# A change to a kernel

A Trainium2 kernel in Tile. Each change is traced through the code before it is run; then its result is given, and at the end why.

## The inputs

From the reference program:

~~~python
kernel_name = 'mk_prb_d1_jaxref_r2_013e1a'
_drawn_inputs = setup_inputs
def setup_inputs(seed: int=0):
    np.random.seed(seed)
    _w = jnp.asarray
    def _L0_attn_setup():
        import jax, jax.numpy as jnp
        import numpy as np
        H = 2048
        D = H // 4
        key = jax.random.key(seed)
        k1, k2, k3, k4, k5 = jax.random.split(key, 5)
        x = jax.random.normal(k1, (4, 2048, H), dtype=jnp.float32)
        s_in = 1.0 / np.sqrt(H)
        Wqkv = jax.random.normal(k2, (H, 3 * D), dtype=jnp.float32) * s_in
        bqkv = jax.random.normal(k3, (3 * D,), dtype=jnp.float32) * 0.01
        Wo = jax.random.normal(k4, (D, H), dtype=jnp.float32) * (1.0 / np.sqrt(D))
        bo = jax.random.normal(k5, (H,), dtype=jnp.float32) * 0.01
        return {'x': x, 'Wqkv': Wqkv, 'bqkv': bqkv, 'Wo': Wo, 'bo': bo}
    _L0_attn_in = _L0_attn_setup()
    def _L0_ffn_setup():
        import jax, jax.numpy as jnp
        import numpy as np
        IN_F = 2048
        OUT_F = 2048
        RANK = 8
        NUM_EXPERTS = 64
        TOP_K = 16
        ROUTER_DIM = 16
        ALPHA = 32
        SCALING = ALPHA / TOP_K
        BOTTLENECK = NUM_EXPERTS * RANK
        key = jax.random.key(seed)
        ks = jax.random.split(key, 5)
        x = jax.random.normal(ks[0], (4, 2048, IN_F), dtype=jnp.float32)
        bound_a = float(np.sqrt(6.0 / IN_F))
        A_w = jax.random.uniform(ks[1], (BOTTLENECK, IN_F), jnp.float32, -bound_a, bound_a)
        B_w = jax.random.normal(ks[2], (OUT_F, BOTTLENECK), dtype=jnp.float32) * 0.02
        Wq_w = jax.random.normal(ks[3], (ROUTER_DIM, IN_F), dtype=jnp.float32) * 0.02
        keys = jax.random.normal(ks[4], (NUM_EXPERTS, ROUTER_DIM), dtype=jnp.float32) * 0.01
        return {'x': x, 'A_w': A_w, 'B_w': B_w, 'Wq_w': Wq_w, 'keys': keys}
    _L0_ffn_in = _L0_ffn_setup()
    _d = {'L0_attn_x': _L0_attn_in['x'], 'L0_attn_Wqkv': _L0_attn_in['Wqkv'], 'L0_attn_bqkv': _L0_attn_in['bqkv'], 'L0_attn_Wo': _L0_attn_in['Wo'], 'L0_attn_bo': _L0_attn_in['bo'], 'L0_ffn_A_w': _L0_ffn_in['A_w'], 'L0_ffn_B_w': _L0_ffn_in['B_w'], 'L0_ffn_Wq_w': _L0_ffn_in['Wq_w'], 'L0_ffn_keys': _L0_ffn_in['keys']}
    _x0 = _d['L0_attn_x']
    _d['L0_attn_x'] = jax.random.normal(jax.random.fold_in(jax.random.key(seed), 1), (2, 2048, 2048), dtype=_x0.dtype)
    del _x0
    return _d
def setup_inputs(seed=0):
    import zlib
    import numpy as np
    out = dict(_drawn_inputs(seed))
    spreads = {}
    factors = {'L0_attn_bqkv': 5.802, 'L0_attn_bo': 5.737}
    for name, (base, spread) in spreads.items():
        noise = np.random.default_rng([zlib.crc32(name.encode()), seed]).standard_normal(out[name].shape)
        drawn = base * np.exp(spread * noise) if base else spread * noise
        out[name] = jnp.asarray(drawn.astype(out[name].dtype))
    for name, factor in factors.items():
        out[name] = (out[name] * factor).astype(out[name].dtype)
    return out
~~~

## The kernel

This version passes the check below. Parts that the changes do not touch are left out, as marked.

~~~python
from contextlib import ExitStack
import concourse.bass as bass
import concourse.tile as tile
from concourse import mybir
from concourse.masks import make_identity
from concourse._compat import with_exitstack
F32 = mybir.dt.float32
FR = mybir.dt.float32r
AF = mybir.ActivationFunctionType
ALU = mybir.AluOpType
AX = mybir.AxisListType
PSUM = bass.MemoryType.PSUM
# ... lines 13 to 16 left out
D = 512
ND = D // P
# ... lines 19 to 30 left out
class Ring:
    def __init__(self, pool, *tags):
        self.pool, self.tags, self.n = pool, tags, 0
    def __call__(self, shape, dtype, name):
        t = self.tags[self.n % len(self.tags)]
        self.n += 1
        n = 1
        for k in shape[1:]:
            n *= k
        whole = self.pool.tile([shape[0], n], dtype, name=name, tag=t, bufs=1)
        flat = whole[:, :n]
        if len(shape) == 2:
            return flat
        axes = [f"a{j}" for j in range(len(shape) - 1)]
        sizes = dict(zip(axes[1:], shape[2:]))
        return flat.rearrange(f"p ({' '.join(axes)}) -> p {' '.join(axes)}", **sizes)
PASSES = ((1, 0), (0, 1), (0, 0))
@with_exitstack
def attn_ffn_kernel(ctx: ExitStack, tc, x, xT, wq, wv, wob, bqk, bv, bo, keysT, out):
# ... lines 50 to 53 left out
    BPB = SEQ // T
# ... lines 55 to 58 left out
    const = ctx.enter_context(tc.tile_pool(name="const", bufs=1))
    sb = ctx.enter_context(tc.tile_pool(name="sb", bufs=1))
    psum = ctx.enter_context(tc.tile_pool(name="psum", bufs=1, space=PSUM))
    def big(*js):
        return Ring(sb, *(f"B{j}" for j in js))
    def wide(*js):
        return Ring(sb, *(f"G{j}" for j in js))
    def half(*js):
        return Ring(sb, *(f"H{j}" for j in js))
    def mid(*js):
        return Ring(sb, *(f"h{j}" for j in js))
    order = [(f"B{j}", 1024) for j in range(37)] + [(f"G{j}", 17 * 64) for j in range(10)]
    order += [(f"h{j}", 9 * 64) for j in range(4)] + [(f"H{j}", 512) for j in range(9)]
    for tag, words in order:
        sb.tile([P, words], F32, name=f"slot{tag}", tag=tag, bufs=1)
# ... lines 74 to 82 left out
    def behind(*keys):
        ctx_ = ExitStack()
        for k in keys:
            ctx_.enter_context(tc.issue_after(last[k].ins))
        return ctx_
# ... lines 88 to 91 left out
    def product(ps, st, mv, first, end):
        for n, (a_, b_) in enumerate(PASSES):
            last["pe"] = nc.tensor.matmul(
                ps, st(a_), mv(b_), start=first and n == 0, stop=end and n == 2
# ... lines 96 to 100 left out
    kp_d = [
        [dram.tile([P, 2, 2, 2, P], F32, name=f"kp_d{kb}_{n}") for n in range(7)] for kb in range(NB)
    ]
    v_d = [scratch(f"v_d{i}_", NT) for i in range(NB)]
    oz_d = [dram.tile([2, ND, P, T], F32, name=f"oz_d{i}") for i in range(NB)]
    sq_d = [[dram.tile([P, HC * P], F32, name=f"sq_d{k}_{fp}") for fp in range(NFP)] for k in range(4)]
    sv_d = [[dram.tile([P, HC // 2, VH], F32, name=f"sv_d{k}_{g}") for g in range(2)] for k in range(4)]
    tw_d = [[dram.tile([P, 2, 2, T], F32, name=f"tw_d{p}_{kk}") for kk in range(ND)] for p in range(2)]
# ... lines 109 to 117 left out
    r_xh = big(*range(22))
    r_xs = big(22, 23, 24)
    r_mb = big(25, 26)
    r_ev = big(27, 28, 29)
    r_xc = Ring(sb, "H7", "H8", "B30", "B31")
    r_wu = Ring(sb, "B34", "B35", "G8", "G9", "B36", "B32", "B33")
    r_wh = wide(0, 1, 2, 3, 4, 5, 6, 7)
    r_ws = mid(0, 1, 2, 3)
# ... lines 126 to 130 left out
    bv_sb = const.tile([P, ND], F32, name="bv_sb")
    kblk = const.tile([P, NT, NE], F32, name="kblk")
    bqk_sb = const.tile([P, 2 * ND], F32, name="bqk_sb")
# ... lines 134 to 143 left out
    def row_stats(mv, xs, parts, st):
        for xt in xs:
            for h in range(xt.shape[1] // 512):
                nc.vector.bn_stats(st[:, parts, :], xt[:, h * 512 : (h + 1) * 512])
                parts += 1
        if parts == 4:
            nc.vector.bn_aggr(mv, st)
        return parts
    def stats_steps(i, r, cols, out):
        v, tiles = {}, {}
        per = C // cols
        def load(k):
            if k < NT * per:
# ... lines 157 to 159 left out
                with behind("hi"):
                    nc.scalar.dma_start(tiles[k], x[r0 : r0 + P, c * cols : (c + 1) * cols])
        def rows(k):
            t, c = divmod(k, per)
            if k == 0:
                v["mv"] = const.tile([P, NT, 2], F32, name="mv", bufs=2)
                for n in range(len(r.tags) - 2):
                    load(n)
            if c == 0:
                v["st"] = const.tile([P, 4, 6], F32, name="st6", bufs=2)
                v["parts"] = 0
            load(k + len(r.tags) - 2)
            v["parts"] = row_stats(v["mv"][:, t, :], [tiles[k]], v["parts"], v["st"])
# ... lines 173 to 203 left out
    def weights(src, shape, eng=None, queue=None):
        ws = r_ws([P, *shape], F32, "ws")
        issued = (queue or nc.sync).dma_start(ws, src)
        if queue is None:
            last["sp"] = issued
# ... lines 209 to 214 left out
        at = 0 if h == 0 else VH - RD
# ... lines 216 to 233 left out
    def values(i, xn, steps):
        qr = router_in()
        for h in range(2):
            ps = [acc() for t in range(NT)]
            for c2 in range(NCH // 2):
                with behind(*(["ev"] if h == 1 and c2 else [])):
# ... lines 240 to 248 left out
                if h == 1:
                    with behind("sp", "pe", "dve"):
                        steps[c2]()
            flush()
            for t in range(NT):
                values_out(i, t, h, r_ev, qr, ps[t])
        return qr
    def first_block():
        xs0 = [r_xs, r_xs, r_xs] + [big(j) for j in range(16, 21)]
# ... lines 258 to 261 left out
        def load(t, cols):
# ... lines 263 to 270 left out
        def normal(t):
            st = const.tile([P, 4, 6], F32, name="st6", bufs=2)
            row_stats(mv[:, t, :], rows[t], 0, st)
# ... lines 274 to 286 left out
        def turn(t, g0=0, g1=NCH // 4):
            sl = slice(t * P, (t + 1) * P)
            for g in range(g0, g1):
# ... lines 290 to 294 left out
                for part in range(2):
                    for j in range(4):
                        hi, lo = (xn[4 * g + j][:, a, sl] for a in range(2))
                        pj = pt[:, j * P : (j + 1) * P]
                        if part == 0:
# ... lines 300 to 318 left out
        load(0, 512)
# ... lines 320 to 322 left out
        def pieces(n):
            with behind("row", "nm", "mul"):
# ... lines 325 to 330 left out
        load(1, 1024)
        ps = [acc() for t in range(NT)]
        for t in range(NT):
            if t + 1 < NT:
                with behind("row"):
                    normal(t + 1)
            if t == 0:
                pieces(6)
                load(2, 1024)
            for c2 in range(N2):
                if t + 1 < NT and c2 == 2:
                    scale(t + 1)
                if t == 0 and c2 == 4:
                    pieces(N2)
                    load(3, 1024)
                    constants()
                if t + 1 < NT and c2 == 6:
                    with behind("pe"):
# ... lines 349 to 351 left out
        for t in range(NT):
            values_out(0, t, 0, r_ev, qr, ps[t])
# ... lines 354 to 359 left out
        for t in range(NT):
            values_out(0, t, 1, r_ev, qr, ps[t])
# ... lines 362 to 415 left out
    def feature_out(i, f, ps, gx, u=None):
        kind, n = divmod(f, ND)
        if kind < 2:
            ev = r_ev([P, T], F32, "ev")
# ... lines 420 to 425 left out
        else:
            zt = r_ev([P, T], F32, "zt")
# ... lines 428 to 433 left out
    def ftile(i, f, xn, gx, then=None):
        ps = acc()
        kind, dc = divmod(f, ND)
        fh, n = divmod(dc, 2)
        whole = []
        for ch in range(2):
            w = r_wu([P, HC, P], F32, "wu")
            last["sp"] = nc.sync.dma_start(w.rearrange("p k f -> p (k f)"), wq[fh, ch, 2 * kind + n])
# ... lines 442 to 456 left out
    def four_sums(w00, w01, w10, w11, dst):
# ... lines 458 to 462 left out
        with behind("store"):
            for k, w in enumerate((w11, w00, w10, w01)):
# ... lines 465 to 477 left out
    PHASES = ("P1", "P2", "P6", "P5", "P3", "P7", "P4")
    WHERE = {"P1": (0, 0), "P2": (0, 1), "P4": (1, 1), "P5": 0, "P6": 1, "P7": 2, "P3": 3}
    GROUPS = ((10, 11, 12, 13), (16, 17, 18, 19), (20, 21, 0, 1), (2, 3, 4, 5))
    T_SLOTS = (14, 15, 30, 31, 22, 23, 24, 36, 34, 35, 32, 33)
    PAIRS = range(1, NB // 2)
    NCP = HC // 2
    xg, tsp, gfs, stat_steps = {}, {}, {}, {}
    ITEMS = {
        ph: ["V", *range(NFP)] if ph in ("P2", "P3") else [*range(NFP), "V"] for ph in PHASES
# ... lines 487 to 492 left out
    def fetch(n):
# ... lines 494 to 504 left out
        last["sp"] = nc.sync.dma_start(ws, src)
# ... lines 506 to 509 left out
    def x_steps(j, ch, a):
        n = 2 * ch + a
        at = {0: 0, 2: 1, 1: 2, 3: 3}[n]
        group = GROUPS[at if j % 2 else 3 - at]
        def load(cp):
            t = big(group[cp])([P, 2, T], F32, "xq")
# ... lines 516 to 519 left out
            )
            xg[j, ch, a, cp] = t
        def norm(cp):
            t, mb = xg[j, ch, a, cp], mbs[2 * j + a]
            nc.vector.tensor_tensor(t, t, mb[:, 0:1, :].to_broadcast([P, 2, T]), ALU.subtract)
            nc.vector.tensor_tensor(t, t, mb[:, 1:2, :].to_broadcast([P, 2, T]), ALU.mult)
        return (
            [lambda cp=cp: load(cp) for cp in range(NCP)],
            [lambda cp=cp: norm(cp) for cp in range(NCP)],
        )
    def split_steps(j, ph, ch, a):
        def one(cp):
            t = xg[j, ch, a, cp]
            hi, lo = (r_t([P, 2, T], FR, "t") for k in range(2))
            split_hi(hi, t)
            split_lo(lo, t, hi)
            tsp[j, ph, cp] = hi, lo
        return [lambda cp=cp: one(cp) for cp in range(NCP)]
    def sum_steps(j, eng, to, x0, x1, op):
        def one(cp):
            eng.tensor_tensor(xg[(j, *to, cp)], xg[(j, *x0, cp)], xg[(j, *x1, cp)], op)
        return [lambda cp=cp: one(cp) for cp in range(NCP)]
    def mixed(*lists):
        n = max(map(len, lists))
        return [
            st for k in range(n) for ls in lists
            for st in ls[k * len(ls) // n : (k + 1) * len(ls) // n]
        ]
    def beside(j, ph):
        b00, b01, b10, b11 = (0, 0), (0, 1), (1, 0), (1, 1)
        more = j + 1 in PAIRS
        s0, s1 = stat_steps.get(2 * j + 2), stat_steps.get(2 * j + 3)
        if ph == "P1":
            t3 = sum_steps(j, nc.vector, b01, b11, b01, ALU.subtract)
            n10, n01, n11 = x_steps(j, *b10), x_steps(j, *b01), x_steps(j, *b11)
            if j > PAIRS[0]:
                return [], mixed(split_steps(j, "P2", *b10), n01[1], n11[1], t3)
            return (
                [n10[0], n01[0], n11[0]],
                mixed(n10[1], split_steps(j, "P2", *b10)) + mixed(n01[1], n11[1]),
            )
        if ph == "P2":
            t3 = sum_steps(j, nc.vector, b01, b11, b01, ALU.subtract) if j == PAIRS[0] else []
            return [], mixed(
                t3, sum_steps(j, nc.vector, b00, b01, b00, ALU.add), split_steps(j, "P6", *b00)
            )
        if ph == "P6":
# ... lines 567 to 600 stand in the diff
        i0, i1 = 2 * j, 2 * j + 1
        if it == "V":
            t_of = [(t, p[:, :VH]) for t, p in enumerate(ps)]
            X_, Y_ = XV, YV
            if ph == "P1":
                X_[j] = r_xv([P, NT, VH], F32, "xv")
            if ph == "P5":
                Y_[j] = [r_yv([P, 2, VH], F32, "yv") for k in range(2)]
            x_at = lambda t: X_[j][:, t, :]
            y_at = lambda t: Y_[j][t // 2][:, t % 2, :]
        else:
            t_of = [(it, ps)]
            if ph == "P1" and it % 2 == 0:
                XU[j, it // 2] = r_xu([P, 2, T], F32, "xu")
            if ph == "P5" and it % 2 == 0:
                g = GROUPS[0 if j % 2 else 3]
                YU[j, it // 2] = big(g[it // 2])([P, 2, T], F32, "yu")
            x_at = lambda f: XU[j, f // 2][:, f % 2, :]
            y_at = lambda f: YU[j, f // 2][:, f % 2, :]
        def result(i, h, n, p, u):
            if it == "V":
                values_out(i, n, h, r_vs, qr, p, u)
            else:
                feature_out(i, ND * (n // 2) + 2 * h + n % 2, p, gx, u)
        if it == "V" and ph in ("P2", "P3"):
            for n, p in t_of:
                u = x_at(n) if ph == "P2" else y_at(n)
                nc.vector.tensor_tensor(qr[:, n, :RD], p[:, :RD], u[:, :RD], ALU.add)
        for n, p in t_of:
            if ph == "P1":
                nc.scalar.copy(x_at(n), p)
            elif ph == "P2":
                result(i0, 0, n, p, x_at(n))
            elif ph == "P6":
                nc.vector.tensor_tensor(x_at(n), x_at(n), p, ALU.add)
            elif ph == "P5":
                nc.vector.tensor_tensor(y_at(n), x_at(n), p, ALU.add)
            elif ph == "P3":
                result(i1, 0, n, p, y_at(n))
            elif ph == "P7":
                result(i1, 1, n, p, y_at(n))
                nc.vector.tensor_tensor(x_at(n), x_at(n), p, ALU.add)
            else:
                result(i0, 1, n, p, x_at(n))
    def phase(j, ph, n):
        loads, steps = beside(j, ph)
        if not loads or callable(loads[0]):
            loads = [loads]
        ops = [tsp[j, ph, cp] for cp in range(NCP)]
        qr, gx = None, {}
        i = 2 * j + (ph in ("P3", "P7"))
        for m, it in enumerate(ITEMS[ph]):
            with behind("sp"):
                for st in loads.pop(0) if loads else []:
                    st()
            ps = [acc() for t in range(NT)] if it == "V" else acc()
            for g in range(2 if it == "V" else 1):
                w = ready.pop(n)
                n += 1
                if it != "V":
                    for c in range(HC):
                        product(
                            ps, lambda a: w[a][:, c * P : (c + 1) * P],
                            lambda b: ops[c // 2][b][:, c % 2, :], c == 0, c == HC - 1,
                        )
                else:
                    for cc in range(HC // 2):
                        c = g * HC // 2 + cc
                        for t in range(NT):
                            sl = slice(t * P, (t + 1) * P)
                            product(
                                ps[t][:, :VH], lambda a: ops[c // 2][a][:, c % 2, sl],
                                lambda b: w[b][:, cc, :], c == 0, c == HC - 1,
                            )
                fetch(n + 1)
            flush()
            if it == "V" and ph in ("P2", "P3"):
                qr = router_in()
            if it == NFP - 2:
                if qr is not None:
                    with behind("pe"):
                        gfs[i] = gates(i, wk)
                h = ph in ("P7", "P4")
                gx = {2 * h + k: gate(gfs[i], 2 * h + k) for k in range(2)} if ph in ("P2", "P3", "P7", "P4") else {}
            phase_out(j, ph, it, ps, qr, gx)
            if qr is not None and it in (0, 1):
                with behind("pe"):
                    if it == 0:
                        qT = router(qr)
                    else:
                        wk = choose(qT)
            for st in steps[m * len(steps) // 7 : (m + 1) * len(steps) // 7]:
                with behind("sp", "pe", "dve"):
                    st()
        return n
# ... lines 696 to 702 stand in the diff
        def load():
            for h in range(2):
                v[h] = ks["R"]([P, T], F32, "kr")
                nc.sync.dma_start(v[h], k_d[kb][h][:, d, :])
        def quad(a, h):
            return v[h].rearrange("p (m a k) -> p a m k", m=2, a=2)[:, a]
        def out():
            if "out" in v:
                nc.sync.dma_start(*v.pop("out"))
        def one(step):
            a00, a01, a10, a11 = (quad(a, h) for a in range(2) for h in range(2))
            tt = nc.vector.tensor_tensor
            out()
            src = {"P1": a00, "P2": a01, "P4": a11, "P5": a11, "P7": a10, "P6": a00, "P3": a01}[step]
            if step == "P5":
                tt(a11, a10, a11, ALU.add)
            if step == "P7":
                tt(a10, a00, a10, ALU.subtract)
            if step == "P6":
                tt(a00, a11, a00, ALU.subtract)
            if step == "P3":
                tt(a01, a01, a00, ALU.subtract)
            st = ks["st"]([P, 2, 2, P], FR, "kst")
            split_hi(st[:, :, 0, :], src)
# ... lines 727 to 734 stand in the diff
            def load():
                for h in range(2):
                    for t in range(2):
                        v[h, t] = ring([P, T], F32, "qs")
                        nc.sync.dma_start(v[h, t], q_d[2 * j + t][h][:, d, :])
            def sums():
                tt(v[1, 1], v[1, 1], v[0, 1], ALU.subtract)
                tt(v[0, 1], v[0, 1], v[0, 0], ALU.subtract)
                tt(v[0, 0], v[1, 1], v[0, 0], ALU.add)
                tt(v[1, 0], v[1, 0], v[0, 0], ALU.subtract)
            def out():
# ... lines 746 to 752 stand in the diff
        if ORDER[n] in ("P4", "P5", "P6", "P7"):
            src = qs_d[j][{"P5": 0, "P6": 1, "P7": 2, "P4": 3}[ORDER[n]]]
        hi, lo = (r_qt([P, 2, T], FR, "qt") for k in range(2))
        nc.sync.dma_start(raw(lo), src)
        qop[j, n] = hi, lo
    def query_split(j, n):
        hi, lo = qop[j, n]
        split_hi(hi, raw(lo))
        split_lo(lo, raw(lo), hi)
    def query_ready(j, n):
        if n + 1 < 7:
            query_load(j, n + 1)
        query_split(j, n)
    def key_load(i):
        if 2 * i >= NPAIR * NKS * 7:
            return
        t = r_kt([P, 2, 2, 2, P], FR, "kt")
        for o in range(2):
            st, n = divmod(2 * i + o, 7)
            j, m = divmod(st, NKS)
            kb = j // 2 * BPB + m // 2
            last["sp"] = nc.sync.dma_start(raw(t[:, o]), kp_d[kb][n][:, m % 2])
            kop[2 * i + o] = t[:, o]
    xn, qr = first_block()
    tile_of = lambda fp, fh: ND * (fp // 2) + 2 * fh + fp % 2
    for i in range(2):
        if i:
            s2 = stats_steps(2, r_xs, 1024, mbs)
            qr = values(i, xn, s2)
        nxt, gx, held, vsum = None, {}, {}, None
        pairs = [(0, True), (1, False), (2, True), (3, False), (4, True), (5, False)]
        if i:
            pairs = [(1, True), (0, False), (3, True), (2, False), (5, True), (4, False)]
        order = [(fp, fh, summed) for fp, summed in pairs for fh in range(2)]
        todo = {}
        if i == 0:
            s1 = stats_steps(1, r_xs, 1024, mbs)
            todo = {3 + k: s1[2 * k : 2 * k + 2] for k in range(4)}
            todo |= {7: s1[8:9], 8: s1[9:]}
        else:
            s3, q = stats_steps(3, r_xs, 1024, mbs), x_steps(1, 0, 0)
            todo = {1 + k: s3[2 * k : 2 * k + 2] for k in range(4)}
            todo |= {0: s2[8:9], 5: s3[8:9] + q[1][:1], 6: s3[9:] + q[1][1:2], 7: q[1][2:]}
            todo[1] = s2[9:] + todo[1]
            todo[3] = q[0] + todo[3]
        for k, (fp, fh, summed) in enumerate(order):
            f = tile_of(fp, fh)
            with behind("pe"):
                if k == 1:
                    qT = router(qr)
                if k == 2:
                    wk = choose(qT)
                if k == 4:
                    gf = gates(i, wk)
            if f >= 2 * ND:
                gx[f - 2 * ND] = gate(gf, f - 2 * ND)
            with behind("sp", "pe", "store"):
                for st in todo.get(k, []):
                    st()
            if k == 3 * ND - 1 and i == 0:
                nxt = norm(1, mbs[1])
            if k == 8 and i:
                r_t = big(*T_SLOTS)
            if (i, k) in ((0, 6), (1, 2), (1, 6), (1, 10)):
                m = 0 if i == 0 else 1 + k // 4
                vsum = m, value_sums_in(m)
            held[fh] = ftile(i, f, xn, gx)
            if k >= 8 and i:
                split_steps(1, "P1", 0, 0)[k - 8]()
            if fh == 1 and summed:
                flat = lambda w: w.rearrange("p k f -> p (k f)")
                four_sums(*(flat(w) for w in held[0] + held[1]), lambda n: sq_d[n][fp])
            if fh == 1 and vsum:
                value_sums(*vsum)
                vsum = None
        xn = nxt
    r_ph = wide(0, 1, 2, 3, 4, 5)
    r_pw = wide(8, 9, 7)
    r_xr = half(6, 7, 8)
    r_xu = big(6, 7, 8)
    r_xv = wide(6)
    r_yv = mid(2, 3)
    r_vs = mid(0, 1)
    r_ev = big(27, 28, 29, 9)
    fetch(0)
    fetch(1)
    n = 0
    for b in range(4, NB):
        stat_steps[b] = stats_steps(b, r_xr, 512, mbs)
    for j in PAIRS:
        for ph in PHASES:
            if j == PAIRS[-1] and ph == "P4":
# ... lines 845 to 850 stand in the diff
    r_M = half(0, 1)
    r_mt = half(2)
    r_mq = half(3)
    r_mbc = half(4, 5)
    r_L = half(6)
    r_rl = half(7)
    r_ot = half(8)
    r_oo = mid(0, 1, 2)
    r_ll = mid(3)
# ... lines 860 to 866 stand in the diff
    onesr = const.tile([P, P], FR, name="onesr")
    nc.scalar.copy(onesr, ones)
    NQ = T // 32
    mr32 = const.tile([P, 32], F32, name="mr32")
    with behind("dve"):
        nc.vector.memset(mr32, 0.0)
    mrT = const.tile([P, 32], F32, name="mrT")
    mhl = const.tile([32 + NQ, 32], FR, name="mhl")
    with behind("dve"):
        nc.vector.memset(raw(mhl), 0.0)
    pick = const.tile([32 + NQ, NQ], F32, name="pick")
    with behind("dve"):
        nc.vector.tensor_tensor(
            pick, ident[: 32 + NQ, :NQ], ident[: 32 + NQ, 32 : 32 + NQ], ALU.add
        )
    def unit(blk, m):
        t = free.pop(0)
        tag_of[blk, m] = t
        S[blk, m] = Ring(sb, t)([P, 2, T], F32, "sp")
        return S[blk, m]
    def greatest(blk, m, a):
        u = S[blk, m]
        if m == 0:
            if a:
                M[blk] = r_M([P, T], F32, "M")
                nc.vector.tensor_tensor(M[blk], u[:, 0, :], u[:, 1, :], ALU.max)
        else:
            nc.vector.tensor_tensor(M[blk], M[blk], u[:, a, :], ALU.max)
    bank = {}
    def score(g):
        st, n = divmod(g, 7)
        j, m = divmod(st, NKS)
        b0, b1 = 2 * j, 2 * j + 1
        step = ORDER[n]
        more = step == "P2"
        ps = bank["P1"] if more else acc()
        bank[step] = ps
        k, q = kop.pop(g), qop[j, n]
        for d in range(2):
            for i, (a, c) in enumerate(PASSES):
                last["pe"] = nc.tensor.matmul(
                    ps, k[:, a, d, :], q[c][:, d, :],
                    start=not more and d == 0 and i == 0, stop=d == 1 and i == 2,
                    skip_group_check=more,
                )
        tt = nc.vector.tensor_tensor
        if step == "P1":
# ... lines 914 to 917 left out
        elif step == "P2":
            nc.scalar.copy(u[:, 0, :], ps)
        elif step == "P5":
            tt(unit(b1, m)[:, 1, :], u[:, 1, :], ps, ALU.add)
            greatest(b0, m, 0)
        elif step == "P3":
            tt(v[:, 0, :], v[:, 1, :], ps, ALU.add)
            greatest(b1, m, 0)
        elif step == "P7":
# ... lines 927 to 929 left out
        elif step == "P4":
# ... lines 931 to 953 left out
    def spread(blk):
        pm = misc()
        nc.tensor.matmul(
            pm, onesr[: 32 + NQ], M[blk].rearrange("p a i -> p (a i)"), start=True, stop=True
        )
        mbc[blk] = r_mbc([P, T], F32, "mbc")
        nc.scalar.copy(mbc[blk], pm)
    blocks = [2 * j + t for j in range(NPAIR) for t in (1, 0)]
    def soft(c):
# ... lines 963 to 979 left out
        elif k > 1:
# ... lines 981 to 988 left out
    def load_v(c):
# ... lines 990 to 993 left out
        last["sp"] = nc.sync.dma_start(raw(vt), v_d[blk // BPB * BPB + k // NT][k % NT])
    def weigh(n):
        c, d = divmod(n, ND)
# ... lines 997 to 1007 left out
        if k == NK - 2 and d == 2:
            lh, ll = lsum[blk]
            with behind("pe"):
# ... lines 1011 to 1015 left out
        if k == NK - 1 and d == ND - 1:
            for d in range(ND):
# ... lines 1018 to 1021 left out
    STEPS = ("P1", "P2", "P6", "P5", "P3", "P7", "P4")
# ... lines 1023 to 1027 left out
    def combos(p, kk):
        v = {}
        tt = nc.vector.tensor_tensor
        def load():
            for h in range(2):
                for c in range(2):
                    v[h, c] = r_tp([P, T], F32, "tp")
                    nc.sync.dma_start(v[h, c], wob[:, h * ND + kk, 2 * p + c, :])
        def sums():
            tt(v[0, 0], v[0, 1], v[0, 0], ALU.subtract)
            tt(v[0, 1], v[1, 1], v[0, 1], ALU.subtract)
            tt(v[1, 1], v[1, 1], v[0, 0], ALU.subtract)
            tt(v[1, 0], v[1, 1], v[1, 0], ALU.subtract)
        def out():
            for at, (a, b) in zip(((0, 0), (1, 1), (1, 0), (0, 1)), ((0, 0), (0, 1), (1, 0), (1, 1))):
                nc.sync.dma_start(tw_d[p][kk][:, a, b, :], v[at])
        return [load, sums, out]
    def moving(p, step, kk):
        small = p == 1 and (2 * STEPS.index(step) + kk // 2) % 4 > 1
        def load():
            n = 2 * p
            if small:
                ws = tw[p, step, kk] = [r_wo1([P, T], F32, "wo") for k in range(2)]
            else:
                ws = tw[p, step, kk] = r_wo([P, 2, T], F32, "wo")
                ws = [ws[:, k, :] for k in range(2)] if step not in ("P1", "P2", "P3") else ws
            if step in ("P1", "P2", "P3"):
                k0, c = {"P1": (kk, n), "P2": (ND + kk, n), "P3": (ND + kk, n + 1)}[step]
                if small:
                    for k in range(2):
                        nc.sync.dma_start(ws[k], wob[:, k0 + k, c, :])
                else:
                    nc.sync.dma_start(ws, wob[:, k0 : k0 + 2, c, :])
            else:
                a, b = {"P5": (0, 0), "P6": (0, 1), "P4": (1, 0), "P7": (1, 1)}[step]
                for k in range(2):
                    nc.sync.dma_start(ws[k], tw_d[p][kk + k][:, a, b, :])
        def split():
            ws = tw[p, step, kk]
            hi, lo = (r_tm[STEPS.index(step)]([P, 2, T], FR, "wb") for k in range(2))
            if small:
                for k in range(2):
                    split_hi(hi[:, k, :], ws[k])
                    split_lo(lo[:, k, :], ws[k], hi[:, k, :])
            else:
                split_hi(hi, ws)
                split_lo(lo, ws, hi)
            for k in range(2):
                tw[p, step, kk + k] = hi[:, k, :], lo[:, k, :]
        return load, split
    def load_x(g):
        j, h = divmod(g, NH)
        for a, b in ((0, 0), (0, 1), (1, 0), (1, 1)):
            t = r_x([P, ND, TH], F32, "xz")
# ... lines 1082 to 1085 left out
    def sums(q, step):
        g = q % (NB // 2 * NH)
        x = {(a, b): X[g, a, b] for a in range(2) for b in range(2)}
        if step == "P2":
            X[g, "S1"] = r_x([P, ND, TH], F32, "xz")
# ... lines 1091 to 1094 left out
        if step == "P3":
            nc.vector.tensor_tensor(x[0, 1], x[0, 1], x[0, 0], ALU.subtract)
    def split(q, step):
        g = q % (NB // 2 * NH)
        src = {
            "P1": (0, 0), "P2": (0, 1), "P6": (0, 0), "P3": (0, 1), "P7": (1, 0), "P4": (1, 1),
        }.get(step)
        src = X[(g, *src)] if src else X[g, "S1"]
        hi, lo = (r_s([P, ND, TH], FR, "s") for a in range(2))
# ... lines 1104 to 1129 left out
    def multiply(q, step, t, ps=None):
        p = q // (NB // 2 * NH)
        sl = slice(t * P, (t + 1) * P)
        more = ps is not None
        ps = ps if more else acc()
        for kk in range(ND):
            st, mv = S_[q, step], tw[p, step, kk]
            for n, (a_, b_) in enumerate(PASSES):
                nc.tensor.matmul(
                    ps, st[a_][:, kk, sl], mv[b_],
                    start=not more and kk == 0 and n == 0, stop=kk == ND - 1 and n == 2,
                    skip_group_check=more,
                )
        return ps
    def combine(q, step, t, ps):
        if step == "P1":
            if t == 0:
                uv[0] = r_u([P, NA, T], F32, "u")
            u = U[q, t] = uv[0][:, t, :]
            last["act"] = nc.scalar.copy(u, ps)
            return
        u = U[q, t]
        if step == "P2":
            finish(q, t, 0, 0, ps)
        elif step == "P6":
            nc.vector.tensor_tensor(u, u, ps, ALU.add)
        elif step == "P5":
            if t == 0:
                uv[1] = r_u([P, NA, T], F32, "u")
            v = uv[1][:, t, :]
            nc.vector.tensor_tensor(v, u, ps, ALU.add)
            for a in range(2):
                nc.gpsimd.tensor_tensor(xo[q, t, a, 1], xo[q, t, a, 1], v, ALU.add)
        elif step == "P3":
            finish(q, t, 0, 1, ps)
        elif step == "P7":
            nc.vector.tensor_tensor(u, u, ps, ALU.add)
            nc.gpsimd.tensor_tensor(xo[q, t, 1, 0], xo[q, t, 1, 0], u, ALU.add)
            finish(q, t, 1, 1, ps)
        elif step == "P4":
            finish(q, t, 1, 0, ps, ALU.subtract)
    NG = NB // 2 * NH
    uv = {}
    jobs = [(q, step) for q in range(2 * NG) for step in STEPS]
    def ahead(n):
        if n >= len(jobs):
            return
        q, step = jobs[n]
        if step == "P1":
            load_x(q % NG)
        sums(q, step)
        if step != "P6" or q == 0:
            if step == "P5" and q:
                split(q, "P6")
            split(q, step)
    NG1 = NKS * 7
    NW = 2 * NK * ND
    total = NPAIR * NG1
    begin = [NG1 * (j + 1) + (9 if j in (0, NPAIR - 1) else 5) for j in range(NPAIR)]
    for i in range(4):
        key_load(i)
    side = {}
# ... lines 1192 to 1211 stand in the diff
    for g in range(begin[-1]):
        if g < total:
            score(g)
            if g % 2:
                key_load(g // 2 + 4)
        j, n = divmod(g, NG1)
        for st in side.get(g, []):
# ... lines 1219 to 1229 stand in the diff
            if begin[i] <= g < begin[i + 1]:
                to = NW * i + NW * (g + 1 - begin[i]) // (begin[i + 1] - begin[i])
                while done < to:
                    weigh(done)
                    done += 1
    kt_, qt_ = list(r_kt.tags), list(r_qt.tags)
    a_, b_ = ([tag_of[blk, m] for m in range(NKS)] for blk in blocks[-2:])
    sp_ = [t for t in free if t not in a_]
    ph_, vt2_ = list(r_ph.tags), list(r_vt.tags)
    assert len(sp_) == 3
    def slots_of(*tags):
        return Ring(sb, *tags)
    r_wo = slots_of(*kt_[:2])
    r_wo1 = mid(0, 1, 2, 3)
    r_x = slots_of(*a_[:6])
    r_s = slots_of(*kt_[2:], *sp_[:2], a_[6])
    r_u = slots_of(a_[7], *b_[:2])
    r_bo = slots_of(sp_[2], vt2_[3])
# ... lines 1248 to 1262 stand in the diff
            ahead(c // 4 - 5)
    more = [moving(1, step, kk) for step in STEPS for kk in range(0, ND, 2)]
    at = [-3, -2, -1, 0, 1, 2, 2, 3, 4, 5, 6, 7, 7, 8, 9, 10, 11]
    for q in range(2 * NG):
        p = q // NG
        for t in range(NA):
            residual(q, t, 0, 0)
        bank = {}
        for n, step in enumerate(STEPS):
            if q == 0 and 1 <= n <= 3:
                for kk in range(0, ND, 2):
                    for part in moving(0, STEPS[n + 3], kk):
                        part()
            if n < 3:
                for t in range(NA):
                    residual(q, t, *((0, 1), (1, 1), (1, 0))[n])
            for t in range(NA):
                ps = multiply(q, step, t, bank.get(t) if step == "P2" else None)
                if step == "P1":
                    bank[t] = ps
                combine(q, step, t, ps)
            ahead(7 * q + n + 3)
            if q == NG - 1 and n == 0:
                load_bo(1)
            while at and at[0] <= n + 7 * q - 7 * (NG - 1):
                at.pop(0)
                k = 14 - len(at)
                if k > 0:
                    with behind("act"):
                        more[k - 1][1]()
                if k < 12:
                    more[k + 2][0]()
def kernel(**inputs):
    import numpy as np
    import concourse.bacc as bacc
    from concourse.bass_utils import run_bass_kernel_spmd
    x = np.ascontiguousarray(inputs["L0_attn_x"]).reshape(-1, C)
    ntok = x.shape[0]
    wqkv = np.asarray(inputs["L0_attn_Wqkv"])
    bqkv = np.asarray(inputs["L0_attn_bqkv"])
    a_t = np.asarray(inputs["L0_ffn_A_w"]).T
    b_t = np.asarray(inputs["L0_ffn_B_w"]).T
    wq_t = np.asarray(inputs["L0_ffn_Wq_w"]).T
    stat = np.concatenate([wqkv[:, : 2 * D], a_t], axis=1)
    stat = stat.reshape(2, NCH // 2, P, 3, 2, 2, P).transpose(4, 0, 3, 5, 2, 1, 6)
    stat = stat.reshape(2, 2, 6, P, NCH // 2 * P)
# ... lines 1309 to 1312 left out
    ob = ob.reshape(P, 2 * ND, C // T, T)
    data = {
# ... lines 1315 to 1319 left out
        "bqk": bqkv[: 2 * D].reshape(2 * ND, P).T,
        "bv": bqkv[2 * D :].reshape(ND, P).T,
# ... lines 1322 to 1332 left out
~~~

## The check

Each version is built for the chip and then run in the instruction-level simulator with its race detector on. The run must end, and the outputs must be finite and agree with the reference within bounds. A version can fail by a data race, a semaphore race, a deadlock, NaN or inf, wrong values, a read of memory that it has not written, or a refusal by the build. The simulator fills memory that was never written with NaN and refuses most reads of bytes that still belong to an earlier tile. Tile gives a tile its slot at its first write; tiles of one tag take their slots in the order in which the code first writes them, while other ready work may be reordered; a deadlock over slots is found when the kernel is built.

## Change 1, to the kernel above

~~~diff
--- before.py
+++ after.py
@@ -567,34 +567,36 @@
             return [], mixed(
                 sum_steps(j, nc.vector, b10, b10, b00, ALU.subtract),
                 sum_steps(j, nc.vector, b00, b11, b00, ALU.subtract), split_steps(j, "P5", *b00),
-                s0[:-2] if more else key_steps(0, 0) + key_steps(0, 1) + key_steps(1, 0),
+                s0[:-2] if more else key_list(0, 3),
             )
         if ph == "P5":
             if more:
                 steps = mixed(split_steps(j, "P3", *b11), s1[:-2])
                 return [], s0[-2:-1] + steps[:6] + s0[-1:] + steps[6:]
-            return [], mixed(
-                split_steps(j, "P3", *b11),
-                [st for m in range(3, 8) for st in key_steps(m // 2, m % 2)],
-            )
+            return [], mixed(split_steps(j, "P3", *b11), key_list(3, 5))
         if ph == "P3":
             if more:
                 n = x_steps(j + 1, *b00)
                 steps = mixed(split_steps(j, "P7", *b01), n[1][:2])
                 return n[0], s1[-2:-1] + steps[:3] + s1[-1:] + steps[3:]
-            return [], mixed(split_steps(j, "P7", *b01), query_steps(0, big(*GROUPS[3])))
+            return [], mixed(
+                split_steps(j, "P7", *b01), query_steps(0, big(*GROUPS[3]), (0,))
+            )
         if ph == "P7":
             if more:
                 n = x_steps(j + 1, *b10)
                 return n[0], mixed(split_steps(j, "P4", *b10), n[1][:2])
-            return [], mixed(split_steps(j, "P4", *b10), query_steps(1, big(*GROUPS[2])))
+            return [], mixed(
+                split_steps(j, "P4", *b10), query_steps(0, big(*GROUPS[3]), (1,)), key_list(5, 7)
+            )
         if more:
             return x_steps(j + 1, *b01)[0] + x_steps(j + 1, *b11)[0], mixed(
                 x_steps(j + 1, *b00)[1][2:], split_steps(j + 1, "P1", *b00)[:2],
             ) + mixed(split_steps(j + 1, "P1", *b00)[2:], x_steps(j + 1, *b10)[1][2:])
-        ks["st"] = big(18, 19)
+        ks["st"] = Ring(sb, "B18", "B19", "H6")
         return [], [lambda: query_load(0, 0)] + mixed(
-            [lambda n=n: query_ready(0, n) for n in range(7)], key_steps(4, 0) + key_steps(4, 1)
+            [lambda n=n: query_ready(0, n) for n in range(7)],
+            key_list(7, 8, False) + query_steps(1, big(*GROUPS[1])),
         )
     XU, YU, XV, YV = {}, {}, {}, {}
     def phase_out(j, ph, it, ps, qr, gx):
@@ -696,7 +698,7 @@
     ORDER = ("P1", "P6", "P2", "P5", "P3", "P7", "P4")
     NPAIR = NB // 2
     NKS = NK // 2
-    ks = {"R": big(25, 26), "st": big(27, 28, 29, 9)}
+    ks = {"R": Ring(sb, "B25", "B26", "H7", "H8"), "st": big(27, 28, 29, 9)}
     qop, kop = {}, {}
     def key_steps(kb, d):
         v = {}
@@ -727,8 +729,20 @@
             split_lo(st[:, :, 1, :], src, st[:, :, 0, :])
             v["out"] = kp_d[kb][ORDER.index(step)][:, :, :, d, :], raw(st)
         steps = ("P1", "P2", "P4", "P5", "P7", "P6", "P3")
-        return [load] + [lambda step=step: one(step) for step in steps] + [out]
-    def query_steps(j, ring):
+        return load, [lambda step=step: one(step) for step in steps] + [out]
+    KEYS = {}
+    def key_list(a, b, more=True):
+        for k in range(a, b + 1):
+            if k not in KEYS:
+                KEYS[k] = key_steps(k // 2, k % 2)
+        steps = [KEYS[a][0]] if a == 0 else []
+        for k in range(a, b):
+            ops = list(KEYS[k][1])
+            if k + 1 < b or more:
+                ops.insert(3, KEYS[k + 1][0])
+            steps += ops
+        return steps
+    def query_steps(j, ring, ds=(0, 1)):
         def steps(d):
             v = {}
             tt = nc.vector.tensor_tensor
@@ -746,7 +760,7 @@
                 for k, at in enumerate(((0, 1), (0, 0), (1, 1), (1, 0))):
                     nc.sync.dma_start(qs_d[j][k][:, d, :], v[at])
             return [load, sums, out]
-        return steps(0) + steps(1)
+        return [st for d in ds for st in steps(d)]
     def query_load(j, n):
         h, t = {"P1": (0, 0), "P2": (1, 0), "P3": (1, 1)}.get(ORDER[n], (0, 0))
         src = q_d[2 * j + t][h]
@@ -845,6 +859,7 @@
                 sA, sB, sC, sD = GROUPS
                 r_qt = big(*sC, *sD, *sA, *sB)
                 r_kt = big(*T_SLOTS[:3], 25, 26)
+                r_vs = r_ev
             n = phase(j, ph, n)
     flush()
     free = [f"B{j}" for j in (*T_SLOTS[3:], 27, 28, 29, 9, 6, 7, 8)] + ["G7", "G8", "G6"]
@@ -860,7 +875,7 @@
     r_tp = mid(0, 1, 2, 3)
     r_ph = wide(0, 1, 2)
     r_vt = wide(3, 4, 5, 9)
-    ks = {"R": mid(0, 1), "st": wide(0, 1, 2, 3, 4, 5)}
+    ks = {"R": mid(0, 1, 2, 3), "st": wide(0, 1, 2, 3, 4, 5)}
     S, tag_of, mbc, pt_, M, L, av, rl_, vt_, lsum = {}, {}, {}, {}, {}, {}, {}, {}, {}, {}
     ones = mid(2)([P, P], F32, "ones")
     nc.vector.memset(ones, 1.0)
@@ -1192,20 +1207,32 @@
     def deal(g, steps, every=1):
         for k, st in enumerate(steps):
             side.setdefault(g + k * every, []).append(st)
-    for n, (kb, d) in enumerate(((5, 0), (5, 1), (6, 0), (6, 1))):
-        deal(2 + 11 * n, key_steps(kb, d))
+    def keys(k, g, load):
+        first, steps = key_steps(k // 2, k % 2)
+        deal(load, [first])
+        deal(g, steps)
+    def spaced(g, steps):
+        for k, st in enumerate(steps):
+            deal(g + (0, 3, 4)[k % 3] + 5 * (k // 3), [st])
+    for n in range(4):
+        keys(8 + n, 3 + 11 * n, 11 * n - 3 if n else 0)
     def small_ring():
-        ks["st"] = mid(2, 3)
-    deal(NG1 + 10, [small_ring] + key_steps(7, 0) + key_steps(7, 1))
-    deal(NG1 + 38, query_steps(2, r_tp), 2)
-    deal(2 * NG1 + 7, query_steps(3, r_tp), 2)
-    slots = [NG1 + 51, *(2 * NG1 + k for k in (20, 37, 43, 49)), *(3 * NG1 + k for k in (7, 13, 19))]
+        ks["R"], ks["st"] = mid(0, 1), mid(2, 3)
+    deal(NG1 + 2, [small_ring])
+    for n, g in ((12, NG1 + 6), (13, NG1 + 18), (14, NG1 + 49), (15, 2 * NG1 + 10)):
+        keys(n, g, g - 3)
+    spaced(NG1 + 36, query_steps(2, r_tp))
+    spaced(2 * NG1 + 19, query_steps(3, r_tp))
+    slots = [2 * NG1 + k for k in (35, 40, 45)] + [3 * NG1 + k for k in (7, 12, 17, 22, 35)]
     for k, g in enumerate(slots):
-        deal(g, combos(k // ND, k % ND), 2)
+        spaced(g, combos(k // ND, k % ND))
     for j in range(1, NPAIR):
-        deal(NG1 * j - 14, [lambda j=j: query_load(j, 0), lambda j=j: query_split(j, 0)], 4)
+        deal(NG1 * j - 14, [lambda j=j: query_load(j, 0), lambda j=j: query_split(j, 0)], 5)
         for n in range(1, 7):
-            deal(NG1 * j - 7 + n, [lambda j=j, n=n: query_load(j, n), lambda j=j, n=n: query_split(j, n)], 3)
+            deal(
+                NG1 * j - 7 + n, [lambda j=j, n=n: query_load(j, n), lambda j=j, n=n: query_split(j, n)],
+                5 if j == 1 else 3,
+            )
     deal(begin[0] - 8, [lambda c=c: load_v(c) for c in range(3)])
     deal(begin[0] - 3, [lambda c=c: soft(c) for c in range(2)])
     done = 0
@@ -1219,11 +1246,11 @@
             with behind("sp"):
                 st()
         if j and j <= NPAIR:
-            if n == 1:
+            if n == 2:
                 maxes(2 * j - 2)
-            if n in (0, 2):
+            if n in (1, 4):
                 with behind("pe"):
-                    spread(2 * j - 1 - n // 2)
+                    spread(2 * j - 1 - n // 4)
         if n == NG1 - 2 and j < NPAIR:
             maxes(2 * j + 1)
         for i in range(NPAIR - 1):
@@ -1248,15 +1275,20 @@
     slots = [*qt_, *b_[2:], *ph_, *vt2_[:3]]
     r_tm = [slots_of(*slots[4 * n : 4 * n + 4]) for n in range(len(STEPS))]
     r_xo = half(0, 1, 2, 3, 4, 5, 6, 7)
+    half_of = {}
     while done < NW * NPAIR:
         weigh(done)
         done += 1
         c, d = divmod(done - NW * (NPAIR - 1), ND)
-        if d == 0 and c in (2, 6, 10, 14):
-            for kk in range(0, ND, 2):
-                with behind("sp"):
-                    for st in moving(0, STEPS[c // 4], kk):
-                        st()
+        if d == 0 and 1 <= c <= 18:
+            k, part = (c - 1) // 2, (c - 1) % 2
+            if part == 0:
+                if k < 8:
+                    half_of[k] = moving(0, STEPS[k // 2], 2 * (k % 2))
+                    with behind("sp"):
+                        half_of[k][0]()
+            elif k:
+                half_of[k - 1][1]()
         if d == 0 and c == 18:
             load_bo(0)
         if d == 0 and c in (20, 24, 28):
~~~

### Trace

1. The diff, in order.
   - `beside`, last pair. P6 takes `key_list(0, 3)` and P5 takes `key_list(3, 5)`. P3 takes only d=0 of `query_steps(0, …)`. P7 takes d=1 plus `key_list(5, 7)`.
   - P4: `ks["st"]` becomes B18, B19, H6. Key 7 and then `query_steps(1, big(*GROUPS[1]))` run beside the `query_ready` calls.
   - `ks["R"]` becomes B25, B26, H7, H8.
   - `key_steps` returns its load apart from its steps. `key_list` is new and `query_steps` takes `ds`.
   - `r_vs = r_ev` is set before the last P4.
   - In the score stage `ks["R"]` is h0 to h3 until `small_ring`. Keys 8 to 15, queries 2 and 3, and `combos` are dealt at new g values.
   - `maxes` and `spread` move by one or two trips.
   - The tail splits each `moving` into a load and a later split.

2. Are all keys produced, once each? SEQ is 2048 and T is 512, so BPB=4, NB=8 and `PAIRS` is 1, 2, 3. `key_list(0,3)` does keys 0, 1, 2 and loads 3. `key_list(3,5)` does 3, 4 and loads 4, 5. `key_list(5,7)` does 5, 6 and loads 6, 7. `key_list(7,8,False)` does 7. `keys(8 + n, …)` gives 8 to 11 and the next loop gives 12 to 15. That is sixteen keys, matching eight kb times two d.

3. Does the early load overrun the R ring? Each key takes two tiles. Even keys hold B25, B26 and odd keys hold H7, H8. The load of k+1 is inserted at index 3 of key k, after key k-1's final `out`, so the old occupants have all their accessors earlier in the code. This closes. Stats tiles of `r_xr` use H6 to H8, and `more` is false in the last pair, so no stats steps are issued beside these keys.

4. Are the later keys stored in time? NKS is 8, so NG1=56. Pair j=2 starts at g=112 with kb=4. `key_load(g // 2 + 4)` reaches i=56 at g=105. Keys 8 and 9 run at g=3 to 10 and 14 to 21, well before. Key 15 runs at 122 to 130, and kb=7 is first fetched with i=77 at g=147. This closes.

5. Which slots does P4 of the last pair touch? `sA, sB, sC, sD = GROUPS` gives sA = 10 to 13, sB = 16 to 19, sC = 20, 21, 0, 1 and sD = 2 to 5. `r_qt = big(*sC, *sD, *sA, *sB)` starts fresh. Each `query_load` takes hi and lo:
   - n=0: B20, B21
   - n=1: B0, B1
   - n=2: B2, B3
   - n=3: B4, B5
   - n=4: B10, B11
   - n=5: B12, B13
   - n=6: hi=B16, lo=B17

   The new `query_steps(1, big(*GROUPS[1]))` also uses B16 to B19. Its load order is `for h … for t`, so in each d v[0,0]=B16, v[0,1]=B17, v[1,0]=B18 and v[1,1]=B19. Do the two users interleave?

6. Expand `mixed`. List A is seven `query_ready` calls. List B is key 7 (seven `one` steps and `out`, no inserted load: 8) plus `query_steps(1)` (6), so 14. With n=14, A contributes `A[k*7//14:(k+1)*7//14]`: A0 at k=1, a middle one A2 at k=5, A5 at k=11, A6 at k=13. B contributes B[k] at every k, after A.
   - k=8, 9, 10: load, sums and out of d=0.
   - k=11: A5 = `query_ready(0,5)` first calls `query_load(0,6)`, whose DMA is `nc.sync.dma_start(raw(lo), src)`, the first write of lo in B17. Then B11 is the d=1 load: v[0,0] in B16 and v[0,1] in B17.
   - k=12: sums of d=1.
   - k=13: A6 = `query_split(0,6)`, `split_hi(hi, raw(lo))` first writes hi in B16 and `split_lo(lo, raw(lo), hi)` follows. Then B13 is out of d=1.

7. Can the d=0 use be waited out? lo(0,6) takes B17 after d=0's v[0,1], whose last reader is the out at k=10. That part is satisfiable. Key 7's B18 and B19 stores also end at k=7, before the d=0 load.

8. Can the d=1 use be waited out? Follow each slot in order of first writes.
   - B17: lo(0,6) comes first, then d=1 v[0,1]. The load of v[0,1] waits for every accessor of lo(0,6), among them `split_lo` at k=13 and the n=6 scores up to g=55.
   - B16: d=1 v[0,0] comes first, then hi(0,6). `split_hi` waits for every accessor of v[0,0], among them `tt(v[0, 1], v[0, 1], v[0, 0], ALU.subtract)` and the out DMA.
   - That `tt` needs v[0,1] loaded.
   - `split_lo(lo, raw(lo), hi)` needs hi written.

   The chain is v[0,1] load → release of lo(0,6) → `split_lo` → `split_hi` → release of v[0,0] → sums → v[0,1] load. It closes on itself. Reordering other ready work cannot break it, as each edge is data or a slot in code order.

9. Does some detail avoid the cycle? A shared Ring object would have, but `r_qt` and the `big(*GROUPS[1])` ring count separately and name the same tags. The former code put query 1 in GROUPS[2] during P7, before the `r_qt` tiles existed, so its tiles ended before B20 was taken. Here d=1's load comes after lo(0,6) in the code, so the conflict is real.

10. The rest, briefly. `r_vs = r_ev` moves value outputs to the four B slots 27, 28, 29, 9; each output tile is short-lived, and the former `ks["st"]` user of those tags ended in P7. In the tail, `half_of[k - 1][1]()` at even c splits pieces 0 to 7 by c=18, each loaded earlier. `spread` follows `maxes` for the earlier blocks at n=2 and n=4, but the one at n=1 rests on `maxes(2*j+1)` from n=54 of the previous pair, as before. The tail and `spread` come after the P4 cycle.

11. Weighing: the cycle over B16 and B17 in the last P4 is certain on every schedule and is found while slots are assigned at the build. No earlier fault appears in the printed lines. The forecast is a deadlock over slots.

Verdict before the run: it deadlocks (chance of passing: 4 in 100).

### Result

The version deadlocked.

~~~text
DeadlockException: Deadlock detected!
Tile qs_12259 (needed by I-12260, InstDMACopy from kernel.py::753) is waiting for a slot of tag 'B17' of pool 'sb' (bufs=1); all of that tag's slots are held by qt_12136.
Tile qt_12135 (needed by I-12269, InstTensorCopy from kernel.py::89) is waiting for a slot of tag 'B16' of pool 'sb' (bufs=1); all of that tag's slots are held by qs_12257.
Tile kt_12434 (needed by I-12435, InstDMACopy from kernel.py::788) is waiting for a slot of tag 'B25' of pool 'sb' (bufs=1); all of that tag's slots are held by kt_12299.
Tile kt_12462 (needed by I-12463, InstDMACopy from kernel.py::788) is waiting for a slot of tag 'B26' of pool 'sb' (bufs=1); all of that tag's slots are held by kt_12323.
Tile kt_12484 (needed by I-12485, InstDMACopy from kernel.py::788) is waiting for a slot of tag 'B14' of pool 'sb' (bufs=1); all of that tag's slots are held by kt_12342.
Tile kt_12507 (needed by I-12508, InstDMACopy from kernel.py::788) is waiting for a slot of tag 'B15' of pool 'sb' (bufs=1); all of that tag's slots are held by kt_12371.
Tile kt_12535 (needed by I-12536, InstDMACopy from kernel.py::788) is waiting for a slot of tag 'B30' of pool 'sb' (bufs=1); all of that tag's slots are held by kt_12402.
Tile vt_13394 (needed by I-13395, InstDMACopy from kernel.py::1009) is waiting for a slot of tag 'G9' of pool 'sb' (bufs=1); all of that tag's slots are held by vt_13230.
Tile kst_12554 (needed by I-12555, InstTensorCopy from kernel.py::89) is waiting for a slot of tag 'G5' of pool 'sb' (bufs=1); all of that tag's slots are held by kst_12420.
Tile kst_12572 (needed by I-12573, InstTensorCopy from kernel.py::89) is waiting for a slot of tag 'G0' of pool 'sb' (bufs=1); all of that tag's slots are held by kst_12439.
Tile kst_12590 (needed by I-12591, InstTensorCopy from kernel.py::89) is waiting for a slot of tag 'G1' of pool 'sb' (bufs=1); all of that tag's slots are held by kst_12496.
[cut]
~~~

## Trying a fix

Step 8 found this cycle: `qs_12259` waiting for B17 under `qt_12136` is query 1's d=1 v[0,1] behind lo(0,6); `qt_12135` waiting for B16 under `qs_12257` is hi(0,6) behind v[0,0]. Query 1 must finish before `query_ready(0, 5)` loads lo(0,6).

~~~diff
--- before.py
+++ after.py
@@ -596,7 +596,7 @@
         ks["st"] = Ring(sb, "B18", "B19", "H6")
         return [], [lambda: query_load(0, 0)] + mixed(
-            [lambda n=n: query_ready(0, n) for n in range(7)],
+            [lambda n=n: query_ready(0, n) for n in range(5)],
             key_list(7, 8, False) + query_steps(1, big(*GROUPS[1])),
-        )
+        ) + [lambda n=n: query_ready(0, n) for n in range(5, 7)]
     XU, YU, XV, YV = {}, {}, {}, {}
     def phase_out(j, ph, it, ps, qr, gx):
~~~

Calls 0 to 4 load only through n=5, in B12 and B13. Both halves of query 1 then leave B16 and B17 before call 5 writes lo(0,6) and call 6 writes hi(0,6), so both slots pass one way. The list still has 22 steps and each split precedes its score. The risk is a later fault among the moved keys, queries and combos, which the first deadlock could hide; their printed times appear to close. Chance of passing: 83 in 100.

The patched version passed the check.

The run confirms that this order builds and passes; no chip ran it. The patch cures the fault for the check: in code order the last two `query_ready` calls now stand behind key 7 and query 1, and the first five are spaced wider among them. The try's counts hold. The try's "Query 1 must finish before" is too strong: the cycle needs shared slots, so separate slots for query 1 would also break it.

## Why change 1 failed

The deciding rule comes from the check's text: a tile takes its slot at its first write, and tiles of one tag do so in code order. Two rings that name the same tags therefore share one order per tag, and the two orders here opposed each other. Before the change, query 1's slot uses all preceded the `r_qt` tiles in the code, so each shared slot passed one way. The kt, vt and kst lines are likely consequences.

On a chip. The build stops while the instructions are being ordered, so no program exists and nothing reaches a chip.

The trace in hindsight. The forecast was right, and step 8 decided it with the very pair of slots that the message prints; steps 5 and 6 supply the correct slots and positions.

Step 4 says "Key 15 runs at 122 to 130"; its eight steps run at 122 to 129.

Step 9 says "A shared Ring object would have". Ten operand tiles, four d=0 tiles and two more fill the 16 slots by position 9, so operand 6 would wrap to B20 and B21, held by operand 0, which P1 scores read up to g=49, while the score at g=6, earlier in the code, already needs operand 6 (not run).

The patched version keeps the early key loads, `r_vs = r_ev` and the moved `spread` calls of steps 3 and 10, and it passes, so those closings hold.

To carry over. When two users take tiles of the same tags, through one ring or through two, and their steps are interleaved, list each tag's first writes in code order. Then check whether one user's late first write feeds the reader that must release a slot the other user is waiting for.
